# A change to a kernel

A Trainium2 kernel in raw Bass. Each change is traced through the code before it is run; then its result is given, and at the end why.

## The inputs

From the reference program:

~~~python
kernel_name = 'mk_xattn_ffn_d1_seqx_r4_8e2e26'
~~~

The reference program's inputs, by name, type and shape:

~~~text
x: float32 [4, 512, 256]
ctx_768: float32 [4, 512, 192]
L0_xattn_Wq: float32 [256, 256]
L0_xattn_bq: float32 [256]
L0_xattn_Wk: float32 [192, 256]
L0_xattn_bk: float32 [256]
L0_xattn_Wv: float32 [192, 256]
L0_xattn_bv: float32 [256]
L0_ffn_Wr: float32 [8, 256]
L0_ffn_W1: float32 [8, 1024, 256]
L0_ffn_b1: float32 [8, 1024]
L0_ffn_W2: float32 [8, 256, 1024]
L0_ffn_b2: float32 [8, 256]
~~~

## The kernel

This version passes the check below. Parts that the changes do not touch are left out, as marked.

~~~python
import math
from contextlib import ExitStack
import concourse.bass as bass
from concourse import mybir
F32 = mybir.dt.float32
F16 = mybir.dt.float16
BF16 = mybir.dt.bfloat16
I32 = mybir.dt.int32
ALU = mybir.AluOpType
ACT = mybir.ActivationFunctionType
AX = mybir.AxisListType
P = 128
B, LQ, D = 4, 512, 256
LK, TXT = 512, 192
E, M = 8, 1024
EPS = 1e-5
LEAST = -3e38
SCALE = float(D) ** -0.5
QT = LQ // P
KT = LK // P
NT = B * QT
DC = D // P
MC = M // P
TXT2 = TXT - P
N = NT * P
META = 4
ROW = D + META
TR = 2 * P
REGION = TR + N
UNITS = 2 * E
RING = 3
QUARTERS = 4
MQ = MC // QUARTERS
EARLY = -(-(2 * (B - 1) * LQ - E * (TR - 1)) // TR)
BLOCKS = (2 * N - EARLY * TR + E * (P - 1)) // P
SINGLES = E - 1
PAIRS = (BLOCKS - SINGLES) // 2
LATE = PAIRS + SINGLES
SLOTS = EARLY + LATE
SEG = 2 * E
XB = 2
MB = 4
def expert_tiles():
    pairs = [(s,) for s in range(EARLY + PAIRS)]
    singles = list(range(EARLY + PAIRS, SLOTS))
    return pairs + [tuple(singles[k:k + 2]) for k in range(0, SINGLES, 2)]
TILES = expert_tiles()
NTILES = len(TILES)
def is_pair(t):
    return TILES[t][0] < EARLY + PAIRS
def halves(t):
    return 2 if is_pair(t) else len(TILES[t])
BEFORE = [sum(halves(k) for k in range(t)) for t in range(NTILES + 1)]
def projection_order():
    def steps(name, b, count):
        return [(name, b, k) for k in range(count)]
# ... lines 57 to 70 left out
def taken_by_vector(use, n):
    return use[0] == "rank" or (use[0] in ("v", "q") and n % 2 == 1)
def build(nc, x, ctxT, Wq, bq, Wk, bk, Wv, bv, WrT, W1T, b1, W2T, b2, rows, out):
    uses = projection_order()
    with ExitStack() as ctx:
        def psum(name, shape, dt=F32):
            return ctx.enter_context(nc.psum_tensor(name, shape, dt))
        def sem(name):
            return ctx.enter_context(nc.semaphore(name))
        def sb(name, shape, dt=F32, scope=ctx):
            return scope.enter_context(nc.sbuf_tensor(name, shape, dt))
# ... lines 82 to 86 left out
        before = sb("before", [P, P], BF16)
# ... lines 88 to 124 left out
        pair_sum = sb("pair_sum", [P, 1])
        early_hot, early_row = (sb(name, [P, EARLY, E]) for name in ("early_hot", "early_row"))
        early_expert, early_at = (sb(name, [P, EARLY]) for name in ("early_expert", "early_at"))
        late_pos, late_seg, late_at, late_stop, late_offset, late_start, late_back, late_expert = (
            sb(name, [P, LATE]) for name in
# ... lines 130 to 148 left out
        place = sb("place", [P, B, 2, QT], I32)
        xm = sb("xm", [P, MB, 2, META])
        gates = sb("gates", [P, 4, 2])
        attn = ExitStack()
        def sa(name, shape, dt=F32):
            return sb(name, shape, dt, attn)
        staged = sa("staged", [P, RING, DC * M])
        kT = sa("kT", [P, DC, LK])
        qT = sa("qT", [P, DC, LQ])
        v_sb = sa("v_sb", [P, KT, D])
        probs = sa("probs", [P, 2, LK])
        probsT = sa("probsT", [P, 2, KT, P])
        bq_sb = sa("bq_sb", [P, DC])
        bqs_sb = sa("bqs_sb", [P, DC])
        bk_sb = sa("bk_sb", [P, DC])
        bv_sb = sa("bv_sb", [P, D])
        b1q = sa("b1q", [P, E, MC])
        negmax = sa("negmax", [P, NT])
        rowsum = sa("rowsum", [P, NT])
        rowinv = sa("rowinv", [P, NT])
        ctx_sb = w2l[:, E - 1, :].bitcast(F32).rearrange("p (c n) -> p c n", c=2)
        xn = w2h[:, E - 1, :].bitcast(F32).rearrange("p (q d) -> p q d", q=QT)
        wq_sb, wk_sb = (w1h[:, E - 1, k * M:(k + 1) * M].bitcast(F32).rearrange("p (c n) -> p c n", c=2) for k in range(2))
        wv_sb = w1l[:, E - 1, 0:M].bitcast(F32).rearrange("p (c n) -> p c n", c=2)
        attn.close()
        moe = ExitStack()
        def sm(name, shape, dt=F32):
            return sb(name, shape, dt, moe)
        g = sm("g", [P, MC, TR])
        b2_sb = sm("b2_sb", [P, E, D])
        gh = sm("gh", [P, MC, TR], F16)
        gl = sm("gl", [P, MC, TR], F16)
        xT = sm("xT", [P, XB, 2 * DC, TR], F16)
        y1 = sm("y1", [P, 2, D])
        y2 = sm("y2", [P, 2, 2, D])
        late_hot, late_row, late_end = (sm(name, [P, LATE, SEG]) for name in ("late_hot", "late_row", "late_end"))
        moe.close()
        proj = [psum(f"proj{i}", [P, 512]) for i in range(2)]
        s_ps = [psum(f"s_ps{i}", [P, 512]) for i in range(2)]
        t_ps = [psum(f"t_ps{i}", [P, 512]) for i in range(2)]
        o_ps = [psum(f"o_ps{i}", [P, 512]) for i in range(2)]
        h_ps = [s_ps[0], s_ps[1], t_ps[0], t_ps[1]]
        y_ps = o_ps
        wk_in = sem("wk_in")
        w_in = sem("w_in")
        wr_in = sem("wr_in")
        bk_in = sem("bk_in")
        b_in = sem("b_in")
        x_in = [sem(f"x_in{i}") for i in range(2)]
        ctx_in = sem("ctx_in")
        b2_in = sem("b2_in")
        prep = sem("prep")
        consts = sem("consts")
        bqs_ready = sem("bqs_ready")
        b1q_ready = sem("b1q_ready")
        proj_full = sem("proj_full")
        proj_free = [sem(f"proj_free{i}") for i in range(2)]
        stats1_ready = sem("stats1_ready")
        stats2_ready = sem("stats2_ready")
        ln_var = sem("ln_var")
        ln_rstd = sem("ln_rstd")
        xn_ready = sem("xn_ready")
# ... lines 211 to 234 left out
        chain = sem("chain")
        tables_ready = sem("tables_ready")
        spare_set = sem("spare_set")
        stored = sem("stored")
# ... lines 239 to 241 left out
        h_full = sem("h_full")
        g_ready = sem("g_ready")
        gs_ready = sem("gs_ready")
        y_full = sem("y_full")
        y_ready = sem("y_ready")
        g_high = sem("g_high")
# ... lines 248 to 250 left out
        def bank_of(*use):
            return proj[uses[use] % 2]
        def unit_tiles(u):
            e = u // 2
            return (w1h[:, e, :], w1l[:, e, :]) if u % 2 == 0 else (w2h[:, e, :], w2l[:, e, :])
        def rows_in(t):
            return 16 * sum(len(TILES[k]) for k in range(t % XB, t + 1, XB))
        def metas_in(t):
            return 16 * sum(len(TILES[k]) for k in range(t % MB, t + 1, MB))
        block = ctx.enter_context(nc.Block())
        @block.sync
        def _(sp):
            def load_unit(u):
                if u >= RING:
                    sp.wait_ge(low_ready, u - RING + 1)
                src = W1T[u // 2] if u % 2 == 0 else W2T[u // 2]
                c = DC if u % 2 == 0 else MC
                sp.dma_start(staged[:, u % RING, :].rearrange("p (c n) -> p c n", c=c),
                             src.rearrange("(c p) n -> p c n", p=P)).then_inc(staged_in[u % RING], 16)
            def load_ctx(b):
                if b:
                    sp.wait_ge(proj_full, uses["v", b - 1, KT - 1] + 1)
                sp.dma_start(ctx_sb[:, 0, :], ctxT[b, 0:P, :]).then_inc(ctx_in, 16)
                sp.dma_start(ctx_sb[0:TXT2, 1, :], ctxT[b, P:TXT, :]).then_inc(ctx_in, 16)
# ... lines 275 to 290 left out
            def load_rows(t):
                if t >= XB:
                    sp.wait_ge(h_full, QUARTERS * (t - XB + 1))
                if t >= MB:
                    sp.wait_ge(added, 16 * BEFORE[t - MB + 1])
                wide = TR if is_pair(t) else P
                for r, slot in enumerate(TILES[t]):
                    first = sp.value_load(row_of[0:1, slot:slot + 1], min_val=0, max_val=E * REGION - wide)
                    sp.dma_start_transpose(xT[:, t % XB, :, r * P:r * P + wide],
                                           rows[bass.ds(first, wide), 0:D].bitcast(F16)).then_inc(xt_in[t % XB], 16)
                    sp.dma_start(xm[:, t % MB, r:r + wide // P, :],
                                 rows[bass.ds(first, wide), D:ROW].rearrange("(h p) d -> p h d", p=P)).then_inc(meta_in[t % MB], 16)
            sp.wait_ge(tables_ready, 1)
            sp.wait_ge(pads_set, 16 * E)
            sp.wait_ge(sent[0], 16 * QT * 4)
# ... lines 306 to 308 left out
            sp.wait_ge(low_ready, UNITS)
            sp.dma_start(b2_sb[:], b2.partition_broadcast(P)).then_inc(b2_in, 16)
            for t in range(2, EARLY):
                load_rows(t)
            sp.wait_ge(tables_ready, 2)
            for i in range(2):
                sp.wait_ge(sent[i], 16 * QT * 4)
# ... lines 316 to 318 left out
            sp.wait_ge(stored, 16 * B)
            sp.wait_ge(added, 16 * BEFORE[NTILES])
        @block.gpsimd
        def _(pool):
# ... lines 323 to 352 left out
            nc.gpsimd.iota(lane[:], pattern=[[P, 2]], base=0, channel_multiplier=1, **exact)
            nc.gpsimd.iota(base[:], pattern=[[REGION, E]], base=TR, channel_multiplier=0, **exact).then_inc(consts, 1)
            pool.wait_ge(prep, 5)
            for e in range(E):
# ... lines 357 to 362 left out
            def rsqrt(which, b, var, done):
                pool.wait_ge(var, b + 1)
                nc.gpsimd.tensor_tensor(rstd[:, which, b * QT:(b + 1) * QT], vare[:, which, b * QT:(b + 1) * QT],
                                        half[:, b * QT:(b + 1) * QT], ALU.pow).then_inc(done, 1)
            def add_bv(b):
                pool.wait_ge(xn_ready, b + 1)
                for q in range(QT):
                    nc.gpsimd.tensor_tensor(x_sb[:, b % 2, q, :], x_sb[:, b % 2, q, :], bv_sb[:], ALU.add).then_inc(bv_added, 1)
# ... lines 371 to 381 left out
            def second_over_first(b):
                pool.wait_ge(gap_ready, b + 1)
                nc.gpsimd.tensor_tensor(ratio[:], euler[:], gap[:], ALU.pow).then_inc(ratio_ready, 1)
            def send_rows(b, k):
                pool.wait_ge(gate_ready, b + 1)
                pool.wait_ge(row_split, 2 * (b + 1))
                for q in range(QT):
                    pool.indirect_dma_start(out=rows, out_offset=bass.IndirectOffsetOnAxis(ap=place[:, b, k, q:q + 1], axis=0),
                                            in_=send[b % 2][:, q, :], in_offset=None).then_inc(sent[b % 2], 16)
            rsqrt(0, 0, ln_var, ln_rstd)
            add_bv(0)
# ... lines 393 to 410 left out
            def scatter(t):
                for r in range(halves(t)):
                    pool.wait_ge(y_ready, BEFORE[t] + r + 1)
                    if r == 0 or not is_pair(t):
                        pool.wait_ge(added, 16 * (BEFORE[t] + r))
                    pool.indirect_dma_start(out=out, out_offset=bass.IndirectOffsetOnAxis(
                                                ap=xm[:, t % MB, r, META - 1:META].bitcast(I32), axis=0),
                                            in_=y2[:, t % 2, r, :], in_offset=None, compute_op=ALU.add).then_inc(added, 16)
            pool.wait_ge(stored, 16 * (B - 1))
            pool.wait_ge(spare_set, 16)
# ... lines 421 to 431 left out
        def _(pe):
            pe.wait_ge(wk_in, 32)
            def begin(use):
                n = uses[use]
                if n >= 2:
                    pe.wait_ge(proj_free[n % 2], n // 2)
                return proj[n % 2]
            def taken(use):
                pe.wait_ge(proj_free[uses[use] % 2], uses[use] // 2 + 1)
            part = [P, TXT2]
            def keys(b):
                pe.wait_ge(ctx_in, 32 * (b + 1))
                for c in range(DC):
                    bank = begin(("k", b, c))
                    for t in range(2):
                        i = nc.tensor.matmul(bank[:, 0:LK], wk_sb[0:part[t], t, c * P:(c + 1) * P],
                                             ctx_sb[0:part[t], t, :], start=(t == 0), stop=(t == 1))
                    i.then_inc(proj_full, 1)
            def values(b):
                for k in range(KT):
                    bank = begin(("v", b, k))
                    for t in range(2):
                        i = nc.tensor.matmul(bank[:, 0:D], ctx_sb[0:part[t], t, k * P:(k + 1) * P],
                                             wv_sb[0:part[t], t, :], start=(t == 0), stop=(t == 1))
                    i.then_inc(proj_full, 1)
            def turn_rows(name, b, src):
                for c in range(DC):
                    bank = begin((name, b, c))
                    for q in range(QT):
                        i = nc.tensor.transpose(bank[:, q * P:(q + 1) * P], src[:, q, c * P:(c + 1) * P], ident[:])
                    i.then_inc(proj_full, 1)
            def turn_x(b):
                pe.wait_ge(xn_ready, b + 1)
                turn_rows("xt", b, xn)
            def queries(b):
                taken(("xt", b, 0))
                taken(("xt", b, 1))
                for c in range(DC):
                    bank = begin(("q", b, c))
                    for t in range(DC):
                        i = nc.tensor.matmul(bank[:, 0:LQ], wq_sb[:, t, c * P:(c + 1) * P], normT[:, t, :],
                                             start=(t == 0), stop=(t == DC - 1))
                    i.then_inc(proj_full, 1)
            def scores(b, q):
# ... lines 476 to 479 left out
                if n >= 2:
                    pe.wait_ge(p_ready, n - 1)
                for c in range(DC):
                    i = nc.tensor.matmul(s_ps[n % 2][:, 0:LK], qT[:, c, q * P:(q + 1) * P], kT[:, c, :],
                                         start=(c == 0), stop=(c == DC - 1))
                i.then_inc(s_full, 1)
            def turn_probs(b, q):
                n = QT * b + q
                pe.wait_ge(p_ready, n + 1)
                if n >= 2:
                    pe.wait_ge(pt_ready, n - 1)
                for k in range(KT):
                    i = nc.tensor.transpose(t_ps[n % 2][:, k * P:(k + 1) * P], probs[:, n % 2, k * P:(k + 1) * P], ident[:])
                i.then_inc(t_full, 1)
            def attend(b, q):
                n = QT * b + q
                pe.wait_ge(pt_ready, n + 1)
                if n >= 2:
                    pe.wait_ge(x2_ready, n - 1)
                for k in range(KT):
                    i = nc.tensor.matmul(o_ps[n % 2][:, 0:D], probsT[:, n % 2, k, :], v_sb[:, k, :],
                                         start=(k == 0), stop=(k == KT - 1))
                i.then_inc(o_full, 1)
            def turn_normal(b):
                pe.wait_ge(xn2_ready, b + 1)
                turn_rows("x2t", b, xn2)
            def logits(b):
                bank = begin(("logits", b, 0))
                taken(("x2t", b, 0))
                taken(("x2t", b, 1))
                for q in range(QT):
                    for c in range(DC):
                        i = nc.tensor.matmul(bank[:, q * E:(q + 1) * E], normT[:, c, q * P:(q + 1) * P],
                                             wr_sb[:, c, :], start=(c == 0), stop=(c == DC - 1))
                i.then_inc(proj_full, 1)
            def ranks(b):
                bank = begin(("rank", b, 0))
                pe.wait_ge(chosen_ready, b + 1)
                m = chosen[:].rearrange("p q e -> p (q e)")
                n = QT * E
                nc.tensor.matmul(bank[:, 0:n], before[:], m, start=True, stop=False, skip_group_check=True)
                for k in range(1, QT):
                    nc.tensor.matmul(bank[:, k * E:n], ones[:], m[:, 0:n - k * E], start=False, stop=False,
                                     skip_group_check=True)
                for k in range(QT):
                    i = nc.tensor.matmul(bank[:, n:n + E], ones[:], m[:, k * E:(k + 1) * E], start=False,
                                         stop=(k == QT - 1), skip_group_check=True)
                i.then_inc(proj_full, 1)
            def add_all(u):
                pe.wait_ge(squared, u + 1)
                bank = begin(("sum", u, 0))
                nc.tensor.matmul(bank[:, 0:2], ones32[:], sq[:, u, :], start=True, stop=True).then_inc(proj_full, 1)
            keys(0)
            pe.wait_ge(w_in, 48)
            values(0)
            pe.wait_ge(consts, 1)
            turn_x(0)
            queries(0)
            pe.wait_ge(wr_in, 16)
            pe.wait_ge(b1q_ready, 1)
            for b in range(B):
                last = b == B - 1
# ... lines 542 to 544 left out
                if b:
                    add_all(u - 1)
                    turn_normal(b - 1)
                turn_probs(b, 0)
                scores(b, 2)
                if b:
                    logits(b - 1)
                turn_probs(b, 1)
                attend(b, 0)
                scores(b, 3)
                add_all(u)
                turn_probs(b, 2)
                attend(b, 1)
                if not last:
                    keys(b + 1)
                turn_probs(b, 3)
                attend(b, 2)
                if not last:
                    add_all(u + 1)
                    turn_x(b + 1)
                else:
                    ranks(b - 1)
                attend(b, 3)
                if not last:
                    values(b + 1)
                    add_all(u + 2)
                    queries(b + 1)
                    if b:
                        ranks(b - 1)
            add_all(UNITS - 3)
            add_all(UNITS - 2)
            add_all(UNITS - 1)
            def hidden(t, experts):
                pe.wait_ge(xt_in[t % XB], rows_in(t))
                wide = TR if is_pair(t) else P
                for m in range(MC):
                    for r, e in enumerate(experts):
                        k = 0
                        for w, x_at in ((w1h, 0), (w1h, DC), (w1l, 0)):
                            for c in range(DC):
                                at = c * M + m * P
                                to = (m % MQ) * TR + r * P
                                i = nc.tensor.matmul(h_ps[m // MQ][:, to:to + wide],
                                                     w[:, bass.ds(e, 1), at:at + P].rearrange("p a n -> p (a n)"),
                                                     xT[:, t % XB, x_at + c, r * P:r * P + wide],
                                                     start=(k == 0), stop=(k == 3 * DC - 1))
                                k += 1
                    if m % MQ == MQ - 1:
                        i.then_inc(h_full, 1)
            def second(t, experts):
                for chunks in (range(0, MC - MQ), range(MC - MQ, MC)):
                    for r in range(halves(t)):
                        e = experts[0] if is_pair(t) else experts[r]
                        if chunks[0] == 0 and t:
                            pe.wait_ge(y_ready, BEFORE[t - 1] + r + 1)
                        for m in chunks:
                            if r == 0 and m % MQ == 0:
                                pe.wait_ge(gs_ready, t * QUARTERS + (m // MQ + 1))
                            parts = ((gh, w2h), (gh, w2l), (gl, w2h))
                            for k, (l, w) in enumerate(parts):
                                i = nc.tensor.matmul(y_ps[r][:, 0:D], l[:, m, r * P:(r + 1) * P],
                                                     w[:, bass.ds(e, 1), m * D:(m + 1) * D].rearrange("p a n -> p (a n)"),
                                                     start=(m == 0 and k == 0), stop=(m == MC - 1 and k == 2))
                        if chunks[-1] == MC - 1:
                            i.then_inc(y_full, 1)
            def experts_of(t):
                return [pe.value_load(expert_of[0:1, s:s + 1], min_val=0, max_val=E - 1) for s in TILES[t]]
            pe.wait_ge(tables_ready, 1)
            now = experts_of(0)
            pe.wait_ge(low_ready, UNITS)
            for t in range(NTILES):
                hidden(t, now)
                if t == 0:
                    turn_normal(B - 1)
                    logits(B - 1)
                if t == 1:
                    ranks(B - 1)
                if t == EARLY - 1:
                    pe.wait_ge(tables_ready, 2)
                then = experts_of(t + 1) if t + 1 < NTILES else None
                second(t, now)
                now = then
        @block.scalar
        def _(act):
            act.dma_start(bk_sb[:], bk).then_inc(bk_in, 16)
            act.dma_start(bq_sb[:], bq).then_inc(b_in, 16)
            act.dma_start(b1_sb[:], b1).then_inc(b_in, 16)
            act.dma_start(bv_sb[:], bv.partition_broadcast(P)).then_inc(b_in, 16)
            act.wait_ge(bk_in, 16)
            def take(use, out_ap, in_ap, bias=None, scale=1.0):
                n = uses[use]
                if taken_by_vector(use, n):
                    return
                act.wait_ge(proj_full, n + 1)
                if bias is None:
                    nc.scalar.activation(out_ap, in_ap, ACT.Copy, scale=scale).then_inc(proj_free[n % 2], 1)
                else:
                    nc.scalar.activation(out_ap, in_ap, ACT.Identity, bias=bias, scale=scale).then_inc(proj_free[n % 2], 1)
            def soft(b, q):
                n = QT * b + q
                act.wait_ge(max_ready, n + 1)
                if n >= 2:
                    act.wait_ge(t_full, n - 1)
                nc.scalar.activation(probs[:, n % 2, :], s_ps[n % 2][:, 0:LK], ACT.Exp, bias=negmax[:, n:n + 1],
                                     accum_out=rowsum[:, n:n + 1]).then_inc(p_ready, 1)
            def take_turned(b, q):
                n = QT * b + q
                act.wait_ge(t_full, n + 1)
                if n >= 2:
                    act.wait_ge(o_full, n - 1)
                nc.scalar.activation(probsT[:, n % 2, :, :].rearrange("p a b -> p (a b)"), t_ps[n % 2][:],
                                     ACT.Copy).then_inc(pt_ready, 1)
            def square(u):
                act.wait_ge(staged_in[u % RING], 16 * (u // RING + 1))
                nc.scalar.activation(unit_tiles(u)[1].bitcast(BF16), staged[:, u % RING, :], ACT.Square,
                                     accum_out=sq[:, u, 0:1]).then_inc(squared, 1)
            def high(u):
                act.wait_ge(scale_ready, u + 1)
                nc.scalar.activation(unit_tiles(u)[0], staged[:, u % RING, :], ACT.Copy,
                                     scale=up[:, u, 0:1].bitcast(F32)).then_inc(high_ready, 1)
            def keys(b):
                for c in range(DC):
                    take(("k", b, c), kT[:, c, :], bank_of("k", b, c)[:, 0:LK], bias=bk_sb[:, c:c + 1])
            def values(b):
                for k in range(KT):
                    take(("v", b, k), v_sb[:, k, :], bank_of("v", b, k)[:, 0:D])
            def queries(b):
                for c in range(DC):
                    take(("q", b, c), qT[:, c, :], bank_of("q", b, c)[:, 0:LQ], bias=bqs_sb[:, c:c + 1], scale=SCALE)
            def turned_rows(name, b):
                for c in range(DC):
                    take((name, b, c), normT[:, c, :], bank_of(name, b, c)[:])
            def store(b):
                act.wait_ge(x2_ready, QT * (b + 1))
                if b:
                    act.wait_ge(stored, 16 * b)
                act.dma_start(out[b * LQ:(b + 1) * LQ, :].rearrange("(t p) d -> p t d", p=P),
                              x_sb[:, b % 2, :, :]).then_inc(stored, 16)
            def load_x(b):
                act.wait_ge(xn2_ready, b - 1)
                act.wait_ge(stored, 16 * (b - 1))
                act.dma_start(x_sb[:, b % 2, :, :], x[b].rearrange("(t p) d -> p t d", p=P)).then_inc(x_in[b % 2], 16)
            keys(0)
            values(0)
            turned_rows("xt", 0)
            act.wait_ge(bqs_ready, 1)
            queries(0)
            act.wait_ge(consts, 1)
            def take_logits(b):
                take(("logits", b, 0), lg[:].rearrange("p a b -> p (a b)"), bank_of("logits", b, 0)[:, 0:QT * E])
            for b in range(B):
                u = QT * b
# ... lines 697 to 705 left out
                square(u)
                if b and b + 1 < B:
                    load_x(b + 1)
                soft(b, 2)
# ... lines 710 to 714 left out
                if b + 1 < B:
                    high(u)
                    square(u + 1)
                    keys(b + 1)
                    take_turned(b, 3)
                    high(u + 1)
                    turned_rows("xt", b + 1)
                    square(u + 2)
                    values(b + 1)
                    high(u + 2)
                    queries(b + 1)
                    square(u + 3)
                else:
                    take_turned(b, 3)
            high(UNITS - 4)
            square(UNITS - 3)
            store(B - 1)
            high(UNITS - 3)
            square(UNITS - 2)
            high(UNITS - 2)
            square(UNITS - 1)
            high(UNITS - 1)
            nc.scalar.activation(warm[:, 1:2], warm[:, 0:1], ACT.Gelu).then_inc(warmed, 1)
            act.wait_ge(warmed, 1)
            act.wait_ge(tables_ready, 1)
            def gelus(t):
                experts = [act.value_load(expert_of[0:1, s:s + 1], min_val=0, max_val=E - 1) for s in TILES[t]]
                wide = TR if is_pair(t) else P
                for s in range(QUARTERS):
                    act.wait_ge(h_full, t * QUARTERS + (s + 1))
                    for m in range(s * MQ, (s + 1) * MQ):
                        for r, e in enumerate(experts):
                            at = (m % MQ) * TR + r * P
                            i = nc.scalar.activation(g[:, m, r * P:r * P + wide], h_ps[s][:, at:at + wide], ACT.Gelu,
                                                     bias=b1_sb[:, bass.ds(e, 1), m:m + 1].rearrange("p a n -> p (a n)"),
                                                     scale=down[:, bass.ds(e * 2, 1), 0:1].rearrange("p a n -> p (a n)").bitcast(F32))
                    i.then_inc(g_ready, 1)
            for t in range(NTILES):
                if t == EARLY:
                    act.wait_ge(tables_ready, 2)
                gelus(t)
                if t == 0:
                    turned_rows("x2t", B - 1)
                    take_logits(B - 1)
        @block.vector
        def _(dve):
            links = [0]
            def link(ins):
                links[0] += 1
                ins.then_inc(chain, 1)
                dve.wait_ge(chain, links[0])
            def set_out():
                dve.wait_ge(b_in, 48)
                dve.wait_ge(consts, 1)
                nc.vector.tensor_scalar(bqs_sb[:], bq_sb[:], SCALE, None, ALU.mult).then_inc(bqs_ready, 1)
                link(nc.vector.tensor_tensor(b1q[:], b1_sb[:], b1_sb[:], ALU.mult))
                link(nc.vector.tensor_scalar(b1q[:], b1q[:], 4.0, None, ALU.mult))
                nc.vector.tensor_reduce(sq[:].rearrange("p (e k) c -> p e k c", k=2)[:, :, 0, 1], b1q[:], AX.X,
                                        ALU.add).then_inc(b1q_ready, 1)
                link(nc.vector.tensor_copy(nextrow[:, 0, :], base[:]))
            def take(use, out_ap, in_ap, *ops):
                n = uses[use]
                if not taken_by_vector(use, n):
                    return
                dve.wait_ge(proj_full, n + 1)
                if ops:
                    nc.vector.tensor_scalar(out_ap, in_ap, *ops).then_inc(proj_free[n % 2], 1)
                else:
                    nc.vector.tensor_copy(out_ap, in_ap).then_inc(proj_free[n % 2], 1)
            def aggregate(which, b, ready, done):
                dve.wait_ge(ready, QT * (b + 1))
                for q in range(QT):
                    i = nc.vector.bn_aggr(mv[:, which, QT * b + q, :], stats[:, which, QT * b + q, :])
                link(i)
                tiles = slice(QT * b, QT * (b + 1))
                nc.vector.tensor_scalar(vare[:, which, tiles], mv[:, which, tiles, 1], EPS, None, ALU.add).then_inc(done, 1)
            def normal(which, b, q, dst, src):
                n = QT * b + q
                return nc.vector.tensor_scalar(dst, src, mv[:, which, n, 0:1], rstd[:, which, n:n + 1],
                                               ALU.subtract, ALU.mult)
            def ln1_moments(b):
                dve.wait_ge(x_in[b % 2], 16 * (b // 2 + 1))
                for q in range(QT):
                    nc.vector.bn_stats(stats[:, 0, QT * b + q, :], x_sb[:, b % 2, q, :]).then_inc(stats1_ready, 1)
                aggregate(0, b, stats1_ready, ln_var)
            def ln1_apply(b):
                dve.wait_ge(ln_rstd, b + 1)
                if b:
                    dve.wait_ge(proj_full, uses["xt", b - 1, 1] + 1)
                for q in range(QT):
                    i = normal(0, b, q, xn[:, q, :], x_sb[:, b % 2, q, :])
                i.then_inc(xn_ready, 1)
            def ln2_apply(b):
                dve.wait_ge(ln2_rstd, b + 1)
                if b:
                    dve.wait_ge(proj_full, uses["x2t", b - 1, 1] + 1)
                    dve.wait_ge(row_split, 2 * b)
                for q in range(QT):
                    i = normal(1, b, q, xn2[:, q, :], x_sb[:, b % 2, q, :])
                i.then_inc(xn2_ready, 1)
            def row_max(b, q):
                n = QT * b + q
                dve.wait_ge(s_full, n + 1)
                nc.vector.tensor_reduce(negmax[:, n:n + 1], s_ps[n % 2][:, 0:LK], AX.X, ALU.max,
                                        negate=True).then_inc(max_ready, 1)
            def invert(b, q):
                n = QT * b + q
                dve.wait_ge(p_ready, n + 1)
                nc.vector.reciprocal(rowinv[:, n:n + 1], rowsum[:, n:n + 1]).then_inc(inv_ready, 1)
            def residual(b, q):
                n = QT * b + q
                dve.wait_ge(inv_ready, n + 1)
                dve.wait_ge(o_full, n + 1)
                dve.wait_ge(bv_added, n + 1)
                nc.vector.scalar_tensor_tensor(out=x_sb[:, b % 2, q, :], in0=o_ps[n % 2][:, 0:D], scalar=rowinv[:, n:n + 1],
                                               in1=x_sb[:, b % 2, q, :], op0=ALU.mult, op1=ALU.add).then_inc(x2_ready, 1)
                dve.wait_ge(x2_ready, n + 1)
                nc.vector.bn_stats(stats[:, 1, n, :], x_sb[:, b % 2, q, :]).then_inc(stats2_ready, 1)
# ... lines 833 to 844 left out
            def low(u):
                dve.wait_ge(high_ready, u + 1)
                hi, lo = unit_tiles(u)
                nc.vector.scalar_tensor_tensor(out=lo, in0=staged[:, u % RING, :], scalar=up[:, u, 0:1].bitcast(F32),
                                               in1=hi, op0=ALU.mult, op1=ALU.subtract).then_inc(low_ready, 1)
            def wide(a):
                return a.unsqueeze(2).to_broadcast([P, QT, E])
            def route_logits(b):
                n = uses["logits", b, 0]
                dve.wait_ge(proj_free[n % 2], n // 2 + 1)
                link(nc.vector.tensor_reduce(top[:], lg[:], AX.X, ALU.max))
                link(nc.vector.tensor_tensor(less_top[:], lg[:], wide(top[:]), ALU.subtract))
            def route_first(b):
                link(nc.vector.scalar_tensor_tensor(out=first_at[:], in0=less_top[:], scalar=0.0, in1=rank8[:],
                                                    op0=ALU.is_equal, op1=ALU.mult))
                link(nc.vector.tensor_reduce(first8[:], first_at[:], AX.X, ALU.max))
                link(nc.vector.tensor_tensor(first_one[:], rank8[:], wide(first8[:]), ALU.is_equal))
            def route_second(b):
                link(nc.vector.scalar_tensor_tensor(out=others[:], in0=first_one[:], scalar=LEAST,
                                                    in1=less_top[:], op0=ALU.mult, op1=ALU.add))
                nc.vector.tensor_reduce(gap[:], others[:], AX.X, ALU.max).then_inc(gap_ready, 1)
                dve.wait_ge(gap_ready, b + 1)
                link(nc.vector.tensor_tensor(second_at[:], others[:], wide(gap[:]), ALU.is_equal))
                link(nc.vector.tensor_tensor(second_at[:], second_at[:], rank8[:], ALU.mult))
                link(nc.vector.tensor_reduce(second8[:], second_at[:], AX.X, ALU.max))
                link(nc.vector.tensor_tensor(second_one[:], rank8[:], wide(second8[:]), ALU.is_equal))
                nc.vector.tensor_tensor(chosen[:], first_one[:], second_one[:], ALU.add).then_inc(chosen_ready, 1)
            def route_gates(b):
                if b >= 2:
                    dve.wait_ge(sent[b % 2], 32 * QT * (b // 2))
                if b == 0:
                    dve.wait_ge(pads_set, 16 * E)
                    dve.wait_ge(spare_set, 16)
                to = send[b % 2][:, :, D:ROW]
                nc.vector.tensor_copy(to[:, :, 2], first8[:])
                nc.vector.tensor_copy(to[:, :, 3].bitcast(I32), token[:, QT * b:QT * (b + 1)])
                dve.wait_ge(ratio_ready, b + 1)
                link(nc.vector.tensor_scalar(exp_sum[:], ratio[:], 1.0, None, ALU.add))
                link(nc.vector.reciprocal(exp_inv[:], exp_sum[:]))
                nc.vector.tensor_copy(to[:, :, 0], exp_inv[:])
                nc.vector.tensor_tensor(to[:, :, 1], ratio[:], exp_inv[:], ALU.mult)
            def route_places(b):
                n = uses["rank", b, 0]
                bank = proj[n % 2]
                dve.wait_ge(proj_full, n + 1)
                ahead = nextrow[:, b, :].unsqueeze(1).to_broadcast([P, QT, E])
                link(nc.vector.tensor_tensor(next_at[:], bank[:, 0:QT * E].rearrange("p (q e) -> p q e", e=E), ahead, ALU.add))
                nc.vector.tensor_tensor(nextrow[:, b + 1, :], bank[:, QT * E:QT * E + E], nextrow[:, b, :],
                                        ALU.add).then_inc(proj_free[n % 2], 1)
                nc.vector.tensor_tensor(place_of[:, 0], next_at[:], first_one[:], ALU.mult)
                link(nc.vector.tensor_tensor(place_of[:, 1], next_at[:], second_one[:], ALU.mult))
                link(nc.vector.tensor_reduce(place_sum[:], place_of[:], AX.X, ALU.add))
                nc.vector.tensor_copy(place[:, b, :, :], place_sum[:]).then_inc(gate_ready, 1)
            def keys(b):
                for c in range(DC):
                    take(("k", b, c), kT[:, c, :], bank_of("k", b, c)[:, 0:LK], bk_sb[:, c:c + 1], None, ALU.add)
            def values(b, chunks=range(KT)):
                for k in chunks:
                    take(("v", b, k), v_sb[:, k, :], bank_of("v", b, k)[:, 0:D])
            def queries(b):
                for c in range(DC):
                    take(("q", b, c), qT[:, c, :], bank_of("q", b, c)[:, 0:LQ], bq_sb[:, c:c + 1], SCALE, ALU.add, ALU.mult)
# ... lines 907 to 963 left out
            def per_slot(a, n, k):
                return a.unsqueeze(2).to_broadcast([P, n, k])
            def per_part(a, n, k):
                return a.unsqueeze(1).to_broadcast([P, n, k])
            def early_table():
# ... lines 969 to 972 left out
                link(nc.vector.tensor_tensor(first_whole[:], last_whole[:], whole_f[:], ALU.subtract))
                link(nc.vector.tensor_tensor(early_hot[:], per_slot(slot_no[:], EARLY, E), per_part(last_whole[:], EARLY, E), ALU.is_ge))
                link(nc.vector.tensor_reduce(early_expert[:], early_hot[:], AX.X, ALU.add))
                nc.vector.tensor_copy(expert_of[:, 0:EARLY], early_expert[:])
                nc.vector.tensor_scalar(rank_of[:, 0:EARLY], early_expert[:], -1.0, float(E), ALU.mult, ALU.add)
                link(nc.vector.scalar_tensor_tensor(out=start_row[:], in0=first_whole[:], scalar=-float(TR), in1=base[:],
                                                    op0=ALU.mult, op1=ALU.add))
                link(nc.vector.tensor_tensor(early_hot[:], per_slot(early_expert[:], EARLY, E), per_part(expert_no[:], EARLY, E), ALU.is_equal))
                link(nc.vector.tensor_tensor(early_row[:], early_hot[:], per_part(start_row[:], EARLY, E), ALU.mult))
                link(nc.vector.tensor_reduce(early_at[:], early_row[:], AX.X, ALU.add))
                nc.vector.tensor_tensor(row_of[:, 0:EARLY], early_at[:], slot_row[:], ALU.add).then_inc(tables_ready, 1)
                link(nc.vector.tensor_scalar(left[:], first_whole[:], -1.0, float(EARLY), ALU.mult, ALU.add))
                link(nc.vector.scalar_tensor_tensor(out=took[:], in0=left[:], scalar=0.0, in1=whole_f[:],
                                                    op0=ALU.max, op1=ALU.min))
                link(nc.vector.scalar_tensor_tensor(out=rest[:], in0=took[:], scalar=float(TR), in1=base[:],
                                                    op0=ALU.mult, op1=ALU.add))
            def late_table():
                end = nextrow[:, B, :]
                link(nc.vector.scalar_tensor_tensor(out=have[:], in0=end, scalar=float(P - 1), in1=rest[:],
                                                    op0=ALU.add, op1=ALU.subtract))
                nc.vector.tensor_scalar(units[:], have[:], P.bit_length() - 1, None, ALU.logical_shift_right)
                link(nc.vector.tensor_scalar(pairs[:], have[:], P.bit_length(), None, ALU.logical_shift_right))
                nc.vector.tensor_copy(odd[:], units[:])
                link(nc.vector.tensor_scalar(lens[:, 0:E], pairs[:], 2.0, None, ALU.mult))
                nc.vector.tensor_reduce(pair_sum[:], lens[:, 0:E], AX.X, ALU.add)
                link(nc.vector.tensor_tensor(lens[:, E:SEG], odd[:], lens[:, 0:E], ALU.subtract))
                nc.vector.tensor_scalar(pair_sum[:], pair_sum[:], 0.5, None, ALU.mult)
                link(nc.vector.tensor_tensor_scan(last_seg[:], lens[:], none[:], 0.0, ALU.add, ALU.add))
                link(nc.vector.tensor_tensor(first_seg[:], last_seg[:], lens[:], ALU.subtract))
                link(nc.vector.scalar_tensor_tensor(out=late_pos[:], in0=slot_min[:], scalar=pair_sum[:], in1=slot_add[:],
                                                    op0=ALU.min, op1=ALU.add))
                link(nc.vector.tensor_tensor(late_hot[:], per_slot(late_pos[:], LATE, SEG), per_part(last_seg[:], LATE, SEG), ALU.is_ge))
                nc.vector.tensor_tensor(odd[:], lens[:, 0:E], first_seg[:, E:SEG], ALU.subtract)
                nc.vector.scalar_tensor_tensor(out=seg_row[:, 0:E], in0=first_seg[:, 0:E], scalar=-float(P), in1=rest[:],
                                               op0=ALU.mult, op1=ALU.add)
                link(nc.vector.tensor_reduce(late_seg[:], late_hot[:], AX.X, ALU.add))
                nc.vector.scalar_tensor_tensor(out=seg_row[:, E:SEG], in0=odd[:], scalar=float(P), in1=rest[:],
                                               op0=ALU.mult, op1=ALU.add)
                link(nc.vector.tensor_scalar(late_seg[:], late_seg[:], float(SEG - 1), None, ALU.min))
                nc.vector.tensor_copy(seg_end[:].rearrange("p (k e) -> p k e", k=2), per_part(end, 2, E))
                link(nc.vector.tensor_tensor(late_hot[:], per_slot(late_seg[:], LATE, SEG), per_part(seg_no[:], LATE, SEG), ALU.is_equal))
                nc.vector.tensor_tensor(late_row[:], late_hot[:], per_part(seg_row[:], LATE, SEG), ALU.mult)
                link(nc.vector.tensor_tensor(late_end[:], late_hot[:], per_part(seg_end[:], LATE, SEG), ALU.mult))
                nc.vector.tensor_reduce(late_at[:], late_row[:], AX.X, ALU.add)
                link(nc.vector.tensor_reduce(late_stop[:], late_end[:], AX.X, ALU.add))
                nc.vector.scalar_tensor_tensor(out=late_offset[:], in0=late_pos[:], scalar=float(P), in1=late_at[:],
                                               op0=ALU.mult, op1=ALU.add)
                link(nc.vector.tensor_tensor(late_stop[:], late_stop[:], slot_wide[:], ALU.subtract))
                nc.vector.tensor_scalar(late_back[:], late_seg[:], float(E), -float(E), ALU.is_ge, ALU.mult)
                link(nc.vector.tensor_tensor(late_start[:], late_offset[:], late_stop[:], ALU.min))
                link(nc.vector.tensor_tensor(late_expert[:], late_seg[:], late_back[:], ALU.add))
                nc.vector.tensor_copy(expert_of[:, EARLY:SLOTS], late_expert[:])
                nc.vector.tensor_scalar(rank_of[:, EARLY:SLOTS], late_expert[:], -1.0, float(E), ALU.mult, ALU.add)
                nc.vector.tensor_tensor(again[:, EARLY:SLOTS], late_offset[:], late_start[:], ALU.subtract)
                nc.vector.tensor_copy(row_of[:, EARLY:SLOTS], late_start[:]).then_inc(tables_ready, 1)
            aggregate(1, B - 1, stats2_ready, ln2_var)
            early_table()
            scale(UNITS - 3)
            low(UNITS - 4)
            scale(UNITS - 2)
            low(UNITS - 3)
            scale(UNITS - 1)
            low(UNITS - 2)
            low(UNITS - 1)
            for u in range(0, UNITS, 2):
                nc.vector.tensor_tensor(undo[:, u // 2:u // 2 + 1], down[:, u, 1:2].bitcast(F32),
                                        down[:, u + 1, 0:1].bitcast(F32), ALU.mult)
            dve.wait_ge(tables_ready, 1)
            def split(t, s, experts):
                dve.wait_ge(g_ready, t * QUARTERS + (s + 1))
                m = slice(s * MQ, (s + 1) * MQ)
                wide = TR if is_pair(t) else P
                scales = [up[:, bass.ds(e * 2, 1), 1:2].rearrange("p a n -> p (a n)").bitcast(F32) for e in experts]
                for r, by in enumerate(scales):
                    n = slice(r * P, r * P + wide)
                    i = nc.vector.tensor_scalar(gh[:, m, n], g[:, m, n], by, None, ALU.mult)
                i.then_inc(g_high, 1)
                dve.wait_ge(g_high, t * QUARTERS + (s + 1))
                for r, by in enumerate(scales):
                    n = slice(r * P, r * P + wide)
                    i = nc.vector.scalar_tensor_tensor(out=gl[:, m, n], in0=g[:, m, n], scalar=by, in1=gh[:, m, n],
                                                       op0=ALU.mult, op1=ALU.subtract)
                i.then_inc(gs_ready, 1)
            def gate(t):
                dve.wait_ge(meta_in[t % MB], metas_in(t))
                for k, slot in enumerate(TILES[t]):
                    n = slice(0, 2) if is_pair(t) else slice(k, k + 1)
                    rank = rank_of[:, slot:slot + 1]
                    first, second, choice = (xm[:, t % MB, n, c] for c in range(3))
                    nc.vector.scalar_tensor_tensor(out=gates[:, 0, n], in0=choice, scalar=rank, in1=first,
                                                   op0=ALU.is_equal, op1=ALU.mult)
                    link(nc.vector.scalar_tensor_tensor(out=gates[:, 1, n], in0=choice, scalar=rank, in1=second,
                                                        op0=ALU.not_equal, op1=ALU.mult))
                    link(nc.vector.tensor_tensor(gates[:, 2, n], gates[:, 0, n], gates[:, 1, n], ALU.add))
                    i = nc.vector.scalar_tensor_tensor(out=gates[:, 3, n], in0=lane[:, 0:halves(t) if is_pair(t) else 1],
                                                       scalar=again[:, slot:slot + 1], in1=gates[:, 2, n],
                                                       op0=ALU.is_ge, op1=ALU.mult)
                i.then_inc(gated, 1)
            def result(t, r, e):
                dve.wait_ge(y_full, BEFORE[t] + r + 1)
                nc.vector.scalar_tensor_tensor(out=y1[:, r, :], in0=y_ps[r][:, 0:D], scalar=undo[:, bass.ds(e, 1)],
                                               in1=b2_sb[:, bass.ds(e, 1), :].rearrange("p a n -> p (a n)"),
                                               op0=ALU.mult, op1=ALU.add).then_inc(y_biased, 1)
                dve.wait_ge(y_biased, BEFORE[t] + r + 1)
                nc.vector.tensor_scalar(y2[:, t % 2, r, :], y1[:, r, :], gates[:, 3, r:r + 1], None,
                                        ALU.mult).then_inc(y_ready, 1)
            def results(t, experts):
                gate(t)
                if t >= 2:
                    dve.wait_ge(added, 16 * BEFORE[t - 1])
                dve.wait_ge(gated, t + 1)
                for r in range(halves(t)):
                    result(t, r, experts[0] if is_pair(t) else experts[r])
            for t in range(NTILES):
                if t == EARLY:
                    dve.wait_ge(tables_ready, 2)
                experts = [dve.value_load(expert_of[0:1, s:s + 1], min_val=0, max_val=E - 1) for s in TILES[t]]
                if t == 0:
                    ln2_apply(B - 1)
                for s in range(QUARTERS):
                    split(t, s, experts)
                if t == 0:
                    dve.wait_ge(b2_in, 16)
                    route_logits(B - 1)
                    route_first(B - 1)
                    route_second(B - 1)
                results(t, experts)
                if t == 0:
                    route_gates(B - 1)
                if t == 1:
                    route_places(B - 1)
                if t == 2:
                    late_table()
def kernel(x, ctx_768, L0_xattn_Wq, L0_xattn_bq, L0_xattn_Wk, L0_xattn_bk, L0_xattn_Wv, L0_xattn_bv,
           L0_ffn_Wr, L0_ffn_W1, L0_ffn_b1, L0_ffn_W2, L0_ffn_b2):
    import numpy as np
    from concourse import bacc
    from concourse.bass_utils import run_bass_kernel_spmd
    def lay(a, *axes):
        a = np.asarray(a)
        return np.ascontiguousarray(a.transpose(*axes) if axes else a)
    arrays = {
        "x": lay(x),
        "ctxT": lay(ctx_768, 0, 2, 1),
        "Wq": lay(L0_xattn_Wq),
        "bq": lay(np.asarray(L0_xattn_bq).reshape(DC, P), 1, 0),
        "Wk": lay(L0_xattn_Wk),
        "bk": lay(np.asarray(L0_xattn_bk).reshape(DC, P), 1, 0),
        "Wv": lay(L0_xattn_Wv),
        "bv": lay(L0_xattn_bv),
        "WrT": lay(L0_ffn_Wr, 1, 0),
        "W1T": lay(L0_ffn_W1, 0, 2, 1),
        "b1": lay(np.asarray(L0_ffn_b1).reshape(E, MC, P), 2, 0, 1),
        "W2T": lay(L0_ffn_W2, 0, 2, 1),
        "b2": lay(L0_ffn_b2),
    }
    nc = bacc.Bacc("TRN2", target_bir_lowering=False, num_devices=1)
    args = [nc.dram_tensor(n, a.shape, mybir.dt.from_np(a.dtype), kind="ExternalInput").ap() for n, a in arrays.items()]
    out = nc.dram_tensor("out", (N + TR, D), F32, kind="ExternalOutput").ap()
    rows = nc.dram_tensor("rows", (E * REGION, ROW), F32).ap()
    build(nc, *args, rows, out)
    r = run_bass_kernel_spmd(nc, [arrays], core_ids=[0])
    return r.results[0]["out"][:N].reshape(B, LQ, D)
~~~

## The check

Each version is built for the chip and then run in the instruction-level simulator with its race detector on. The run must end, and the outputs must be finite and agree with the reference within bounds. A version can fail by a data race, a semaphore race, a deadlock, NaN or inf, wrong values, a read of memory that it has not written, or a refusal by the build. The simulator fills memory that was never written with NaN and refuses most reads of bytes that still belong to an earlier tile.

## Change 1, to the kernel above

~~~diff
--- before.py
+++ after.py
@@ -176,8 +176,8 @@
             return sb(name, shape, dt, moe)
         g = sm("g", [P, MC, TR])
         b2_sb = sm("b2_sb", [P, E, D])
-        gh = sm("gh", [P, MC, TR], F16)
-        gl = sm("gl", [P, MC, TR], F16)
+        gh = sm("gh", [P, 2, MC, TR], F16)
+        gl = sm("gl", [P, 2, MC, TR], F16)
         xT = sm("xT", [P, XB, 2 * DC, TR], F16)
         y1 = sm("y1", [P, 2, D])
         y2 = sm("y2", [P, 2, 2, D])
@@ -578,6 +578,8 @@
                 pe.wait_ge(xt_in[t % XB], rows_in(t))
                 wide = TR if is_pair(t) else P
                 for m in range(MC):
+                    if t and m % MQ == 0:
+                        pe.wait_ge(g_ready, (t - 1) * QUARTERS + (m // MQ + 1))
                     for r, e in enumerate(experts):
                         k = 0
                         for w, x_at in ((w1h, 0), (w1h, DC), (w1l, 0)):
@@ -602,7 +604,7 @@
                                 pe.wait_ge(gs_ready, t * QUARTERS + (m // MQ + 1))
                             parts = ((gh, w2h), (gh, w2l), (gl, w2h))
                             for k, (l, w) in enumerate(parts):
-                                i = nc.tensor.matmul(y_ps[r][:, 0:D], l[:, m, r * P:(r + 1) * P],
+                                i = nc.tensor.matmul(y_ps[r][:, 0:D], l[:, t % 2, m, r * P:(r + 1) * P],
                                                      w[:, bass.ds(e, 1), m * D:(m + 1) * D].rearrange("p a n -> p (a n)"),
                                                      start=(m == 0 and k == 0), stop=(m == MC - 1 and k == 2))
                         if chunks[-1] == MC - 1:
@@ -612,16 +614,18 @@
             pe.wait_ge(tables_ready, 1)
             now = experts_of(0)
             pe.wait_ge(low_ready, UNITS)
+            hidden(0, now)
+            turn_normal(B - 1)
+            logits(B - 1)
             for t in range(NTILES):
-                hidden(t, now)
+                then = None
+                if t + 1 < NTILES:
+                    if t + 1 == EARLY:
+                        pe.wait_ge(tables_ready, 2)
+                    then = experts_of(t + 1)
+                    hidden(t + 1, then)
                 if t == 0:
-                    turn_normal(B - 1)
-                    logits(B - 1)
-                if t == 1:
                     ranks(B - 1)
-                if t == EARLY - 1:
-                    pe.wait_ge(tables_ready, 2)
-                then = experts_of(t + 1) if t + 1 < NTILES else None
                 second(t, now)
                 now = then
         @block.scalar
@@ -742,6 +746,8 @@
                 wide = TR if is_pair(t) else P
                 for s in range(QUARTERS):
                     act.wait_ge(h_full, t * QUARTERS + (s + 1))
+                    if t:
+                        act.wait_ge(gs_ready, (t - 1) * QUARTERS + (s + 1))
                     for m in range(s * MQ, (s + 1) * MQ):
                         for r, e in enumerate(experts):
                             at = (m % MQ) * TR + r * P
@@ -1045,12 +1051,12 @@
                 scales = [up[:, bass.ds(e * 2, 1), 1:2].rearrange("p a n -> p (a n)").bitcast(F32) for e in experts]
                 for r, by in enumerate(scales):
                     n = slice(r * P, r * P + wide)
-                    i = nc.vector.tensor_scalar(gh[:, m, n], g[:, m, n], by, None, ALU.mult)
+                    i = nc.vector.tensor_scalar(gh[:, t % 2, m, n], g[:, m, n], by, None, ALU.mult)
                 i.then_inc(g_high, 1)
                 dve.wait_ge(g_high, t * QUARTERS + (s + 1))
                 for r, by in enumerate(scales):
                     n = slice(r * P, r * P + wide)
-                    i = nc.vector.scalar_tensor_tensor(out=gl[:, m, n], in0=g[:, m, n], scalar=by, in1=gh[:, m, n],
+                    i = nc.vector.scalar_tensor_tensor(out=gl[:, t % 2, m, n], in0=g[:, m, n], scalar=by, in1=gh[:, t % 2, m, n],
                                                        op0=ALU.mult, op1=ALU.subtract)
                 i.then_inc(gs_ready, 1)
             def gate(t):
@@ -1083,25 +1089,27 @@
                 dve.wait_ge(gated, t + 1)
                 for r in range(halves(t)):
                     result(t, r, experts[0] if is_pair(t) else experts[r])
-            for t in range(NTILES):
+            def splits(t):
                 if t == EARLY:
                     dve.wait_ge(tables_ready, 2)
                 experts = [dve.value_load(expert_of[0:1, s:s + 1], min_val=0, max_val=E - 1) for s in TILES[t]]
-                if t == 0:
-                    ln2_apply(B - 1)
                 for s in range(QUARTERS):
                     split(t, s, experts)
-                if t == 0:
-                    dve.wait_ge(b2_in, 16)
-                    route_logits(B - 1)
-                    route_first(B - 1)
-                    route_second(B - 1)
-                results(t, experts)
+                return experts
+            ln2_apply(B - 1)
+            now = splits(0)
+            dve.wait_ge(b2_in, 16)
+            route_logits(B - 1)
+            route_first(B - 1)
+            route_second(B - 1)
+            for t in range(NTILES):
+                then = splits(t + 1) if t + 1 < NTILES else None
+                results(t, now)
+                now = then
                 if t == 0:
                     route_gates(B - 1)
+                    route_places(B - 1)
                 if t == 1:
-                    route_places(B - 1)
-                if t == 2:
                     late_table()
 def kernel(x, ctx_768, L0_xattn_Wq, L0_xattn_bq, L0_xattn_Wk, L0_xattn_bk, L0_xattn_Wv, L0_xattn_bv,
            L0_ffn_Wr, L0_ffn_W1, L0_ffn_b1, L0_ffn_W2, L0_ffn_b2):
~~~

### Trace

1. The diff, hunk by hunk.
 - `gh`, `gl`: gain a dimension of 2, so later tensors of the `moe` scope move.
 - `hidden`: for t > 0, each quarter of `h_ps` waits on `g_ready`.
 - `second`: reads `l[:, t % 2, m, ...]`.
 - PE loop: `hidden(t + 1)` goes before `second(t)`; `ranks(B - 1)` moves from t = 1 to t = 0, after `hidden(1)`; the `tables_ready` 2 wait stays ahead of `experts_of(5)`.
 - `gelus`: waits on `gs_ready` of tile t-1 before rewriting `g`.
 - `split`: writes `gh`/`gl` slot t % 2.
 - Vector loop: `splits(t + 1)` before `results(t)`; `route_places(B - 1)` at t = 0, `late_table()` at t = 1.

2. Constants. EARLY = ceil((3072 - 2040) / 256) = 5. BLOCKS = 3832 // 128 = 29, SINGLES 7, PAIRS 11, LATE 18, SLOTS 23. NTILES = 16 + 4 = 20; tiles 0..15 are pairs, 16..18 have two singles, 19 has one.

3. Space. `moe` in bytes: g 8192, b2_sb 8192, gh 8192, gl 8192, xT 4096, y1 2048, y2 4096, three late tables 3 × 1152 = 3456; total 46464. `attn`: staged 24576, kT, qT, v_sb, probs, probsT 5 × 4096 = 20480, bq/bqs/bk 24, bv 1024, b1q 256, three statistics 192; total 46552. The scopes share a base after `attn.close()`, so `moe` stays 88 bytes below `attn`, and the peak is still set by `attn`. Small padding of the 8-byte tensors only enlarges `attn`.

4. The layout shift changes which old bytes are overwritten. gh is at 16384 (staged slot 2), gl at 24576 (kT, qT), xT at 32768 (v_sb, formerly kT), y1 at 36864 (probs), y2 at 38912 (probs, probsT), late tables from 43008 (probsT end, small vectors). Can the earliest writer, the DMA into xT, hit v_sb while `attend(3, 3)` reads it? The sync queue waits `sp.wait_ge(tables_ready, 1)`. That increment is in `early_table`, after `aggregate(1, B - 1, stats2_ready, ln2_var)` with stats2_ready >= 16. Each such increment follows `x2_ready`, which follows `dve.wait_ge(o_full, n + 1)`. All 16 attends have completed, so v_sb, probsT and, through them, kT, qT and probs are finished with.

5. gh over staged slot 2: last unit there is 14. `split(0)` waits g_ready, which comes after h_full, after `pe.wait_ge(low_ready, UNITS)`; `low(14)` and `high(14)` are done. gl, y1 and y2 are written later still. The late tables reach bv, b1q and part of negmax: `bv_added`, `p_ready` and the PE chain precede `tables_ready` 1, and `late_table` comes after `results(1)`.

6. PSUM reuse of `h_ps`. Formerly `second(t-1)` waited for every gs_ready before the next hidden. Now `hidden(1)`, m = 0 waits g_ready >= 1, m = 2 waits 2, m = 4 waits 3, m = 6 waits 4. `h_ps[m // MQ]` for m = 0, 1 is bank s_ps[0], whose reader is gelu quarter 0, which gives count 1. Middle, `hidden(10)`: 9 × 4 + 1 = 37, the first quarter of tile 9. Last, `hidden(19)`: 73..76. No PE write meets an ACT read in a bank.

7. `g` has one copy. `gelus(1)`, s = 0 waits `gs_ready` >= 1; that increment is on the last gl write of quarter 0, and it follows the g_high wait, so both reads of `g[:, 0:2]` are complete. For t = 19: 18 × 4 + s + 1. Closed by the new ACT wait.

8. `gh`/`gl` slots. Can `splits(2)` overwrite slot 0 while `second(0)` reads it? Vector order is splits(0), splits(1), results(0), splits(2). `results(0)` waits y_full 1 and 2, the last matmuls of both halves. In general splits(t) follows results(t-2), and every half of tile t-2 has been waited for. The last, splits(19), follows results(17), halves 2. RAW: `second(t)` waits gs_ready t × 4 + quarter + 1, and slot t % 2 is the one split wrote.

9. y_ps: `second(t)` waits y_ready BEFORE[t-1] + r + 1 before the first chunk of each r. The start/stop groups of `second` are not interrupted by `hidden`, and their banks differ anyway.

10. Could the new order deadlock? Start: hidden(0), gelus(0), split(0). PE does `turn_normal(3)`, needing xn2_ready 4, which `ln2_apply(B - 1)` gives before `splits(0)`. ACT takes x2t and logits after gelus(0). Vector routes, sets chosen_ready 4, then enters splits(1). PE runs hidden(1), then ranks (chosen_ready already reachable), then second(0). Results(0) gets y_full, and `route_places` finds the rank proj_full. This closes without a cycle.

11. Middle trip t = 8: PE hidden(9) needs g_ready of 8, whose ACT waits gs_ready of 7; vector does splits(9), then results(8). `second(8)` needs y_ready of tile 7, produced by results(7), preceded by splits(8), fed by hidden(8), issued before second(7). Rows: load_rows(9) needs h_full 32 (hidden(7)) and added 16 × BEFORE[6] (scatter(5)). All lie earlier. Last: hidden(19) before second(18), then second(19) with no hidden.

12. Late entry. PE waits tables_ready 2 before second(4). `late_table` runs after results(1), which needs only second(1). load_rows(5) also needs `sent[1]` at 256, from `send_rows(3)` in an omitted part of the pool queue. Its gate_ready 4 now comes after results(0), earlier than before. A position after scatter(0), scatter(1) or up to scatter(3) is reachable, as second(3) precedes hidden(5). The exact position is left out.

13. Vector data. `route_gates` waits ratio_ready 4; gap_ready was given before. `late_table` reads `nextrow[:, B, :]`, written in `route_places(3)`; links in it and many waits separate the two. It writes columns 5..22 of expert_of, rank_of, row_of, while early tiles read 0..4; splits(5) waits tables_ready 2.

14. Rows in DRAM: early loads and the sends of batch 3 were already unordered for tile 4, which is loaded before the `sent` waits. Early tiles hold whole 256-row blocks of batches 0..2, so addresses differ. Tiles 2 and 3 merely join that case.

15. xm, gates, y2. load_rows(t + 4) waits for scatter(t), after gate(t). At the last trip gate(19) follows results(18) with no split between: `gates[:, 3]` is rewritten only after two `link` waits on later vector instructions, and the engine is strict FIFO according to the Trainium skill's TensorE page, so the earlier read is done. y2 is guarded by `added` 16 × BEFORE[t-1].

16. Operands: gh and gl slices are 3-D on Vector and 2-D on PE, F16 as before. Both engines hold at most four expert values live, two now and two next.

17. Weighing. No fault found. The riskiest new access is the write of `gh` slot t % 2 while PE may still read tile t-2, closed by `dve.wait_ge(y_full, BEFORE[t] + r + 1)` in results(t-2). The remaining uncertainty is the omitted pool order. The version is expected to pass.

Verdict before the run: it passes the check (chance of passing: 87 in 100).

### Result

The version passed the check. It also gave the right result on a Trainium2 chip.

## Why change 1 passed

A near version failed with a data race:

~~~text
RaceCondition: Single-core race (core 0)
WRITE(g) without proper synchronization with prior op READ(g) which is DVE instruction #380, but this WRITE is only synchronized with DVE instructions through #378.
Prior Instruction I-10422 : DVE TensorScalarPtr wait:S[g_high]>=1 out=[dt.float16@gl_set:[[4096, 128], [1, 512]]] in=[dt.float32@g_set:[[2048, 128], [1, 512]], dt.float32@up_set:R[DVE_tmp_10419][[32, 128], [1, 1]], dt.float16@gh_set:[[4096, 128], [1, 512]]] op0=AluOpType.mult reverse0=False op1=AluOpType.subtract reverse1=False apply_transpose=False is_tensor_scalar_addr=False is_scalar_tensor_tensor=True is_tensor_tensor_scan=False negate_second_output=False  update:S[gs_ready]++1
[cut]
~~~

From that version to this one:

~~~diff
--- before.py
+++ after.py
@@ -579,4 +579,6 @@
                 wide = TR if is_pair(t) else P
                 for m in range(MC):
+                    if t and m % MQ == 0:
+                        pe.wait_ge(g_ready, (t - 1) * QUARTERS + (m // MQ + 1))
                     for r, e in enumerate(experts):
                         k = 0
@@ -745,4 +747,6 @@
                 for s in range(QUARTERS):
                     act.wait_ge(h_full, t * QUARTERS + (s + 1))
+                    if t:
+                        act.wait_ge(gs_ready, (t - 1) * QUARTERS + (s + 1))
                     for m in range(s * MQ, (s + 1) * MQ):
                         for r, e in enumerate(experts):
~~~

The change moves `hidden(t + 1)` ahead of `second(t)`, yet `g` keeps one copy. Before it, `second(t-1)` waited for every `gs_ready` of tile t-1 before `hidden(t)`, so `h_full` of tile t also told ACT that the splits had finished reading `g`. That implied order is gone.

`act.wait_ge(gs_ready, (t - 1) * QUARTERS + (s + 1))` restores it. For t = 1, s = 0 the value is 1, reached by the last `gl` write of quarter 0.

The near version lacks this line. Its message names a WRITE(g) against the READ(g) of I-10422, a DVE instruction that waits `S[g_high]>=1` and increments `gs_ready`: the `gl` instruction of `split(0, 0)`. The writer is not named; likely it is the quarter 0 gelu of `gelus(1)`. It was ordered only through #378, while the read is #380.

The near version also lacks `pe.wait_ge(g_ready, (t - 1) * QUARTERS + (m // MQ + 1))`, which keeps `hidden(t)` from rewriting an `h_ps` bank while gelu still reads it. The message does not reach that pair; each line removed alone is not run.

The deciding rule comes from the code and the message: when one engine's compute instructions read a buffer and another engine's compute instruction writes it next, that writer must be ordered after the last read, by its own wait or through other engines' waits. The new slots of `gh` and `gl` are held by the `y_full` waits in `results(t-2)`.

The trace in hindsight. The forecast was right. Step 7 decided it: it found the single `g` and the ACT wait that orders the pair in the near version's message; step 6 closed `h_ps` the same way. The counts 20 tiles, 46464 and 46552 bytes, 37 and 73..76 recount correctly.

Step 14 is false in "Tiles 2 and 3 merely join that case". In the old loop no printed wait ordered their loads before the sends of batch 3 either: `route_places` followed `results(1)`, which did not need `hidden(2)`. They were in that case already.

Step 12 rested on the left-out pool order. The pass settles in the simulator that this order neither deadlocks nor races, and the chip run gave the right result.

To carry over. When a producer's matmuls are moved ahead of the consumer's in a software pipeline, list each single-copy buffer between them (here `g` and `h_ps`) and find the explicit wait that replaces the order the old sequence implied.
